# A change to a kernel

A Trainium2 kernel in raw Bass. Each change is traced through the code before it is run; then its result is given, and at the end why.

## The inputs

From the reference program:

~~~python
kernel_name = 'mk_conv_preact_d1_conv_nchw256_988218'
_drawn_inputs = setup_inputs
def setup_inputs(seed: int = 0):
    np.random.seed(seed)
    _w = jnp.asarray
    def _rec_inputs():
        import jax
        import jax.numpy as jnp
        _gk = jax.random.key(seed)
        x = -0.000125 + 0.9999 * jax.random.normal(jax.random.fold_in(_gk, 1), (8, 256, 128, 128), jnp.float32)
        return x
    x = _rec_inputs()
    def _L0_conv_setup():
        import jax, jax.numpy as jnp
        import numpy as np
        B, C, H, W = (8, 256, 128, 128)
        HEADS = 16
        HEADC = C // HEADS
        EPS = 1e-05
        def _layernorm(x, w, b):
            mean = jnp.mean(x, axis=-1, keepdims=True)
            std = jnp.std(x, axis=-1, keepdims=True, ddof=1)
            return (x - mean) / (std + EPS) * w + b
        key = jax.random.key(seed)
        k1, k2 = jax.random.split(key)
        x = jax.random.normal(k1, (B, C, H, W), dtype=jnp.float32)
        w_qkv = jax.random.normal(k2, (3 * C, C), dtype=jnp.float32) * (1.0 / np.sqrt(C))
        b_qkv = jnp.zeros((3 * C,), dtype=jnp.float32)
        kln_w = jnp.ones((HEADS, HEADC), dtype=jnp.float32)
        kln_b = jnp.zeros((HEADS, HEADC), dtype=jnp.float32)
        vln_w = jnp.ones((HEADS, HEADC), dtype=jnp.float32)
        vln_b = jnp.zeros((HEADS, HEADC), dtype=jnp.float32)
        return {'x': x, 'w_qkv': w_qkv, 'b_qkv': b_qkv, 'kln_w': kln_w, 'kln_b': kln_b, 'vln_w': vln_w, 'vln_b': vln_b}
    _L0_conv_all = _L0_conv_setup()
    _L0_conv_in = {k: v for k, v in _L0_conv_all.items() if k in ('w_qkv', 'b_qkv', 'kln_w', 'kln_b', 'vln_w', 'vln_b', )}
    del _L0_conv_all
    return {
        "x": x,
        "L0_conv_w_qkv": _L0_conv_in["w_qkv"],
        "L0_conv_b_qkv": _L0_conv_in["b_qkv"],
        "L0_conv_kln_w": _L0_conv_in["kln_w"],
        "L0_conv_kln_b": _L0_conv_in["kln_b"],
        "L0_conv_vln_w": _L0_conv_in["vln_w"],
        "L0_conv_vln_b": _L0_conv_in["vln_b"],
    }
def setup_inputs(seed=0):
    import zlib
    import numpy as np
    out = dict(_drawn_inputs(seed))
    spreads = {'L0_conv_b_qkv': (0.0, 0.1),
     'L0_conv_kln_w': (1.0, 0.2),
     'L0_conv_kln_b': (0.0, 0.1),
     'L0_conv_vln_w': (1.0, 0.2),
     'L0_conv_vln_b': (0.0, 0.1)}
    factors = {}
    for name, (base, spread) in spreads.items():
        noise = np.random.default_rng([zlib.crc32(name.encode()), seed]).standard_normal(out[name].shape)
        drawn = base * np.exp(spread * noise) if base else spread * noise
        out[name] = jnp.asarray(drawn.astype(out[name].dtype))
    for name, factor in factors.items():
        out[name] = (out[name] * factor).astype(out[name].dtype)
    return out
~~~

## The kernel

This version passes the check below. Parts that the changes do not touch are left out, as marked.

~~~python
from contextlib import ExitStack
import concourse.bass as bass
from concourse import mybir
B, C, H, W = 8, 256, 128, 128
N = H * W
HEADS, D = 16, 16
J = D - 1
P = 128
HALVES = C // P
NG = 32
GROUP = C // NG
PAIR = 2 * 3 * D
PAIRS = HEADS // 2
GN_EPS, LN_EPS = 1e-5, 1e-5
SLOT = 1024
ISLOTS = N // SLOT
SLOTS = ISLOTS + 3
BLOCK = 2048
PARTS = BLOCK // SLOT
BLOCKS = N // BLOCK
QTOK = 512
QUARTERS = BLOCK // QTOK
QPP = QUARTERS // PARTS
IQ = QUARTERS * BLOCKS
TILE = 128
GT = 2
STEPS = BLOCK // (TILE * GT)
SPQ = STEPS // QUARTERS
STOK = TILE * GT
FIRST = 3
LEAD = 4
ISTEPS = STEPS * BLOCKS
KV = 2 * HEADS * J
UNITS = 2 * PARTS
IU = UNITS * BLOCKS
IMAGE_OWN = 9
GRANT = 2
Y_SCALE = 64.0
W_SCALE = 1024.0
M_SCALE = 1024.0
TINY = 1e-30
C_MASK, C_AVG, C_KEPT = 0, 128, 256
C_HEL, C_QG, C_EG, C_QL, C_EL = 256, 316, 348, 380, 508
C_WIDTH = 636
fp32 = mybir.dt.float32
fp16 = mybir.dt.float16
ALU = mybir.AluOpType
ACT = mybir.ActivationFunctionType
AX = mybir.AxisListType
RMAX = bass.bass_isa.ReduceOp.max
def build(nc, x, w_qkv, b_qkv, kln_w, kln_b, vln_w, vln_b, consts, out):
    x_v = x.rearrange("b (a p) h w -> b p a (h w)", p=P)
    out_v = out.rearrange("b (a p) h w -> b p a (h w)", p=P)
    ctx = ExitStack()
    with ctx:
        def sb(name, shape, dt):
            return ctx.enter_context(nc.sbuf_tensor(name, shape, dt))
        def sem(name):
            return ctx.enter_context(nc.semaphore(name))
        ring = sb("ring", [P, SLOTS, HALVES, SLOT], fp32)
# ... lines 61 to 71 left out
        tab = sb("tab", [P, C_KEPT], fp32)
# ... lines 73 to 85 left out
        stats = sb("stats", [P, HALVES, N // 512, 6], fp32)
        chan = sb("chan", [P, HALVES, 2], fp32)
        dev = sb("dev", [P, HALVES], fp32)
# ... lines 89 to 97 left out
        at = [0]
        def setup_room(rows, width):
            at[0] += width
            assert at[0] <= 2 * HALVES * SLOT
            return room[0:rows, at[0] - width:at[0]]
# ... lines 103 to 116 left out
        prod = ctx.enter_context(nc.psum_tensor("prod", [P, 4, 512], fp32))
        acc = ctx.enter_context(nc.psum_tensor("acc", [P, 2, 512], fp32))
        small = ctx.enter_context(nc.psum_tensor("small", [P, 512], fp32))
        hel = tab2[0:PAIR, C_HEL - C_KEPT:C_HEL - C_KEPT + 60].rearrange("p (v x) -> p v x", v=2)
        avg = tab[:, C_AVG:C_AVG + P]
        mask = tab[:, C_MASK:C_MASK + P]
        consts_in = sem("consts_in")
        setup_cleared = sem("setup_cleared")
# ... lines 125 to 128 left out
        setup_wmax = sem("setup_wmax")
        setup_brow = sem("setup_brow")
        setup_rows = sem("setup_rows")
        setup_scale = sem("setup_scale")
        setup_done = sem("setup_done")
        first_in = [sem(f"first_in{i}") for i in range(ISLOTS)]
        refill_in = [sem("refill_in_even"), sem("refill_in_odd")]
        stored = [sem("stored_even"), sem("stored_odd")]
        chan_ready = sem("chan_ready")
        group_sum = sem("group_sum")
        var_ready = sem("var_ready")
        std_ready = sem("std_ready")
        normed_first = sem("normed_first")
        normed = sem("normed")
# ... lines 143 to 161 left out
        added = sem("added")
# ... lines 163 to 165 left out
        stats_done = sem("stats_done")
        carried = {e.engine: sem(f"carried_{n}") for n, e in (("sp", nc.sync), ("act", nc.scalar), ("pool", nc.gpsimd))}
        dve_step = sem("dve_step")
        block = ctx.enter_context(nc.Block())
        def slot(i):
            return ring[:, i % SLOTS:i % SLOTS + 1, :, :] if isinstance(i, int) else \
                ring[:, bass.ds(i % SLOTS, 1), :, :]
        def quarter(b, k, q):
            tok = (q % QPP) * QTOK
            return slot((b * BLOCKS + k) * PARTS + q // QPP)[:, :, :, tok:tok + QTOK]
        def step_of(b, k, j):
            tok = (j * STOK) % SLOT
            return slot((b * BLOCKS + k) * PARTS + j * STOK // SLOT)[:, :, :, tok:tok + STOK]
        def staged(t, j):
            tok = (j % SPQ) * STOK
            return t[:, j // SPQ:j // SPQ + 1, :, tok:tok + STOK]
        def settled(eng):
            eng.sem_inc(carried[eng.engine], 1)
        def images(eng, body):
            with eng.Fori(0, B - 1) as b:
                body(b, True)
            body(B - 1, False)
        def blocks(eng, body):
            body(0, True, False)
            with eng.Fori(1, BLOCKS - 1) as k:
                body(k, False, False)
            body(BLOCKS - 1, False, True)
        @block.sync
        def _(sp):
            for i in range(ISLOTS):
                sp.dma_start(ring[:, i, :, :], x_v[0, :, :, i * SLOT:(i + 1) * SLOT]).then_inc(first_in[i], 16)
            sp.dma_start(ring[:, ISLOTS, :, :], x_v[1, :, :, 0:SLOT]).then_inc(refill_in[0], 16)
            sp.wait_ge(setup_done, 1)
            sp.dma_start(ring[:, ISLOTS + 1, :, :], x_v[1, :, :, SLOT:2 * SLOT]).then_inc(refill_in[1], 16)
            ring_flat = ring[:, :, :, :].rearrange("p s a n -> p (s a n)")
            def slot_at(i):
                return ring_flat[:, bass.ds((i % SLOTS) * (HALVES * SLOT), HALVES * SLOT)]\
                    .rearrange("p (a n) -> p a n", a=HALVES)
            def tokens_at(t, pair, odd):
                o = (pair // (ISLOTS // 2)) * (C * N) + (pair % (ISLOTS // 2)) * (2 * SLOT) + odd * SLOT
                return bass.AP(tensor=t.tensor, offset=o, ap=[[N, P], [P * N, HALVES], [1, SLOT]])
            def store(i, odd):
                sp.wait_ge(added, GRANT + 4 * i + 2 * odd + 2)
                settled(sp)
                sp.dma_start(tokens_at(out, i, odd), slot_at(2 * i + odd)).then_inc(stored[odd], 16)
            def refill(i, odd):
                sp.wait_ge(stored[1 - odd], 16 * (i - ISLOTS // 2))
                sp.wait_ge(refill_in[odd], 16 * (i - ISLOTS // 2))
                settled(sp)
                sp.dma_start(slot_at(2 * i + odd), tokens_at(x, i, odd)).then_inc(refill_in[odd], 16)
            with sp.Fori(0, (B - 1) * ISLOTS // 2 - 1) as i:
                store(i, 0)
                refill(i + ISLOTS // 2 + 1, 0)
                store(i, 1)
                refill(i + ISLOTS // 2 + 1, 1)
            with sp.Fori((B - 1) * ISLOTS // 2 - 1, B * ISLOTS // 2) as i:
                store(i, 0)
                sp.wait_ge(stored[1], 16 * (i + 1))
                settled(sp)
                store(i, 1)
                sp.wait_ge(stored[0], 16 * (i + 1))
                settled(sp)
            sp.wait_ge(stored[0], 16 * (B * ISLOTS // 2))
            sp.wait_ge(stored[1], 16 * (B * ISLOTS // 2 + 1))
        @block.gpsimd
        def _(pool):
            nc.gpsimd.memset(klw, 0.0)
            nc.gpsimd.memset(klb, 0.0).then_inc(setup_cleared, 1)
            pool.wait_ge(setup_wmax, 1)
            nc.gpsimd.partition_all_reduce(amax, wmax[:, 0, :], P, RMAX).then_inc(setup_amax, 1)
            def lows(b, k, j):
                pool.wait_ge(hi_ready, 2 * ISTEPS * b + STEPS * k + j + 1)
                settled(pool)
                nc.gpsimd.tensor_tensor(staged(y_lo, j), step_of(b, k, j), staged(y_hi, j),
                                        ALU.subtract).then_inc(split_ready, 1)
            def lows_again(b, k, q):
                pool.wait_ge(hi_ready, ISTEPS * (2 * b + 1) + STEPS * k + SPQ * (q + 1))
                settled(pool)
                nc.gpsimd.tensor_tensor(y_lo[:, q:q + 1, :, :], quarter(b, k, q),
                                        y_hi[:, q:q + 1, :, :], ALU.subtract).then_inc(split_ready, SPQ)
            def scale_v(n, j):
                pool.wait_ge(inv_ready, n + 1)
                v = kv[:, j % 4, :, HEADS:, 0:J]
                nc.gpsimd.tensor_tensor(v, v, inv_kv[:, j % 4, :, :, None].to_broadcast([P, GT, HEADS, J]),
                                        ALU.mult).then_inc(v_scaled, 1)
            def sigmas(n, j):
                pool.wait_ge(sigma_ready, n + 1)
                s16 = kv[:, j % 4, :, :, J]
                nc.gpsimd.tensor_tensor(s16, sigma[:, j % 4, :, :],
                                        eps_h[:, None, :].to_broadcast([P, GT, 2 * HEADS]),
                                        ALU.add).then_inc(pool_sig, 1)
                pool.wait_ge(pool_sig, n + 1)
                nc.gpsimd.tensor_tensor(sig_kv[:, j % 4, :, :], kv[:, j % 4, :, 0:HEADS, J],
                                        kv[:, j % 4, :, HEADS:, J], ALU.mult).then_inc(sig_kv_ready, 1)
            def image(b, more):
                for j in range(LEAD):
                    lows(b, 0, j)
                def body(k, first, last):
                    n0 = (b * BLOCKS + k) * STEPS
                    for j in range(STEPS):
                        if not (first and j < 2):
                            scale_v(n0 + j - 2, (j - 2) % STEPS)
                        if not (first and j < 1):
                            sigmas(n0 + j - 1, (j - 1) % STEPS)
                        if j + LEAD < STEPS:
                            lows(b, k, j + LEAD)
                        elif not last:
                            lows(b, k + 1, j + LEAD - STEPS)
                    if last:
                        sigmas(n0 + STEPS - 1, STEPS - 1)
                        scale_v(n0 + STEPS - 2, STEPS - 2)
                        scale_v(n0 + STEPS - 1, STEPS - 1)
                blocks(pool, body)
                for q in range(QPP):
                    lows_again(b, 0, q)
                with pool.Fori(0, BLOCKS - 1) as k:
                    for q in range(QUARTERS):
                        if q + QPP < QUARTERS:
                            lows_again(b, k, q + QPP)
                        else:
                            lows_again(b, k + 1, q + QPP - QUARTERS)
                for q in range(QPP, QUARTERS):
                    lows_again(b, BLOCKS - 1, q)
            images(pool, image)
        @block.scalar
        def _(act):
            act.dma_start(tab[:, :], consts[:, 0:C_KEPT]).then_inc(consts_in, 16)
            act.dma_start(tab2, consts[:, C_KEPT:]).then_inc(consts_in, 16)
            with nc.allow_non_contiguous_dma(reason="small parameters"):
# ... lines 295 to 306 left out
            def group_std(b):
                act.wait_ge(var_ready, b + 1)
                nc.scalar.activation(std[:, :], gvar[:, :], ACT.Sqrt).then_inc(std_ready, 1)
            def normalise(b, k, q):
                v = quarter(b, k, q)
                for a in range(HALVES):
                    ins = nc.scalar.activation(v[:, :, a, :], v[:, :, a, :], ACT.Identity,
                                               scale=y_scale[:, a:a + 1], bias=y_shift[:, a:a + 1])
                ins.then_inc(normed, 1)
            def highs(b, k, j, first):
                q = j // SPQ
                if first and q < FIRST:
                    act.wait_ge(normed_first, FIRST * b + q + 1)
                else:
                    act.wait_ge(normed, (IQ - FIRST) * b + QUARTERS * k + q - FIRST + 1)
                if not first:
                    act.wait_ge(projected, ISTEPS * b + STEPS * k + j - STEPS + 1)
                settled(act)
                nc.scalar.activation(staged(y_hi, j), step_of(b, k, j), ACT.Copy).then_inc(hi_ready, 1)
            def highs_again(b, k, q, first):
                if first:
                    act.wait_ge(projected, SPQ * (IQ * b + IQ - QUARTERS + q + 1))
                elif q % QPP == 0:
                    act.wait_ge(half_read, PARTS * (BLOCKS * b + k - 1) + q // QPP + 1)
                else:
                    act.wait_ge(mixed, IU * b + UNITS * (k - 1) + 2 * (q // QPP) + 2)
                settled(act)
                nc.scalar.activation(y_hi[:, q:q + 1, :, :], quarter(b, k, q), ACT.Copy).then_inc(hi_ready, SPQ)
            def squares(n, j, waits):
                act.wait_ge(biased, n + 1)
                if waits:
                    act.wait_ge(summed, n - 1)
                nc.scalar.activation(
                    scratch[:, j % 2, 0:GT * KV].rearrange("p (t h j) -> p t h j", t=GT, j=J),
                    kv[:, j % 4, :, :, 0:J], ACT.Square).then_inc(squared, 1)
            def roots(n, j):
                act.wait_ge(summed, n + 1)
                nc.scalar.activation(sigma[:, j % 4, :, :], sigma[:, j % 4, :, :], ACT.Sqrt,
                                     scale=1.0 / (D - 1)).then_inc(sigma_ready, 1)
            def image(b, more):
                for j in range(LEAD):
                    highs(b, 0, j, True)
                def body(k, first, last):
                    n0 = (b * BLOCKS + k) * STEPS
                    for j in range(STEPS):
                        squares(n0 + j, j, not (first and j < 2))
                        if not (first and j < 1):
                            roots(n0 + j - 1, (j - 1) % STEPS)
                        if j + LEAD < STEPS:
                            highs(b, k, j + LEAD, first)
                        elif not last:
                            highs(b, k + 1, j + LEAD - STEPS, False)
                        if j % SPQ == 0:
                            q = j // SPQ + FIRST
                            if q < QUARTERS:
                                normalise(b, k, q)
                            elif not last:
                                normalise(b, k + 1, q - QUARTERS)
                    if last:
                        roots(n0 + STEPS - 1, STEPS - 1)
                blocks(act, body)
                for q in range(QPP):
                    highs_again(b, 0, q, True)
                act.wait_ge(u_prod, b + 1)
                nc.scalar.activation(u_mat, prod[:, 0:2, 0:C + 1], ACT.Copy).then_inc(u_ready, 1)
                def body_b(k, first, last):
                    for u in range(UNITS):
                        n = IU * b + UNITS * k + u
                        part, half = u // 2, u % 2
                        q = QPP * part + QPP + half
                        if q < QUARTERS:
                            highs_again(b, k, q, first)
                        elif not last:
                            highs_again(b, k + 1, q - QUARTERS, False)
                        if first and u == 0:
                            act.wait_ge(shift_ready, b + 1)
                        act.wait_ge(added, n + 1)
                        settled(act)
                        nc.scalar.activation(
                            scratch[:, half:half + 1, :], slot((b * BLOCKS + k) * PARTS + part)[:, :, half, :],
                            ACT.Identity, scale=x_scale[:, half:half + 1],
                            bias=shift[:, half:half + 1]).then_inc(shifted, 1)
                blocks(act, body_b)
                if more:
                    group_std(b + 1)
            group_std(0)
            images(act, image)
        @block.vector
        def _(dve):
            count = [0, 0]
            def own(ins):
                count[1] += 1
                ins.then_inc(dve_step, 1)
                dve.wait_ge(dve_step, count[0] + count[1])
            def slot_stats(i, k, part, pieces):
                for p in pieces:
                    a, h = p % 2, p // 2
                    at = part * (SLOT // 512) + h
                    o = stats[:, a, k * (BLOCK // 512) + at, :] if isinstance(k, int) else \
                        stats[:, a, bass.ds(k * (BLOCK // 512) + at, 1), :]
                    v = slot(i)[:, 0, a, h * 512:(h + 1) * 512] if isinstance(i, int) else \
                        slot(i)[:, :, a, h * 512:(h + 1) * 512]
                    dve.bn_stats(o, v).then_inc(stats_done, 1)
            def first_stats(slots):
                for i in slots:
                    dve.wait_ge(first_in[i], 16)
                    slot_stats(i, i // PARTS, i % PARTS, range(4))
            dve.memset(ones, 1.0)
            dve.wait_ge(consts_in, 16 * 10)
            qg = tab2[0:PAIR, C_QG - C_KEPT:C_QG - C_KEPT + 32]
            eg = tab2[0:PAIR, C_EG - C_KEPT:C_EG - C_KEPT + 32]
            for t in range(PAIRS):
                own(dve.tensor_scalar(lk[:, t, :], qg, klw[:, t:t + 1], None, ALU.mult))
# ... lines 420 to 430 left out
            for i, bank in enumerate((0, 1, 3)):
                own(dve.tensor_reduce(wmax[:, i, :], prod[:, bank, 0:KV].rearrange("p (h j) -> p h j", j=J),
                                      AX.X, ALU.max, apply_absolute_value=True))
            own(dve.tensor_tensor(wmax[:, 0, :], wmax[:, 0, :], wmax[:, 1, :], ALU.max))
            dve.tensor_tensor(wmax[:, 0, :], wmax[:, 0, :], wmax[:, 2, :], ALU.max).then_inc(setup_wmax, 1)
            dve.wait_ge(act_setup, 2)
            own(dve.tensor_reduce(gl_max[:, 0:2], g_mat[:, :, 0:C], AX.X, ALU.max, apply_absolute_value=True))
            dve.tensor_reduce(gl_max[:, 2:4], l_mat[:, :, :], AX.X, ALU.max, apply_absolute_value=True).then_inc(setup_rows, 1)
            first_stats(range(6, 9))
            dve.wait_ge(setup_scale, 1)
# ... lines 441 to 456 left out
                own(dve.tensor_copy(w_hi[:, a, :], ws))
                own(dve.tensor_tensor(w_lo[:, a, :], ws, w_hi[:, a, :], ALU.subtract))
            own(dve.tensor_tensor(ws.rearrange("p (h j) -> p h j", j=J),
                                  prod[:, 3, 0:KV].rearrange("p (h j) -> p h j", j=J), heads, ALU.mult))
            own(dve.tensor_scalar(bias[:, :], ws, Y_SCALE, None, ALU.mult))
            dve.tensor_copy(gmean[:, :], tab[:, 0:HALVES]).then_inc(added, GRANT)
            dve.tensor_copy(dev[:, :], tab[:, 0:HALVES]).then_inc(stored[1], 16)
            dve.tensor_copy(gvar[:, :], tab[:, 0:HALVES]).then_inc(setup_done, 1)
            def channel_stats(b):
                dve.wait_ge(stats_done, 64 * (b + 1))
                dve.memset(dev[:, :], 0.0)
                for a in range(HALVES):
                    ins = dve.bn_aggr(chan[:, a, :], stats[:, a, :, :])
                ins.then_inc(chan_ready, 1)
            def finish_stats(b):
                dve.wait_ge(group_sum, 2 * b + 1)
                own(dve.tensor_copy(gmean[:, :], small[:, 0:HALVES]))
                own(dve.tensor_tensor(dev[:, :], chan[:, :, 0], gmean[:, :], ALU.subtract))
                own(dve.tensor_tensor(dev2[:, :], dev[:, :], dev[:, :], ALU.mult))
                dve.tensor_tensor(dev[:, :], dev2[:, :], chan[:, :, 1], ALU.add).then_inc(chan_ready, 1)
                dve.wait_ge(group_sum, 2 * b + 2)
                dve.tensor_scalar(gvar[:, :], small[:, 0:HALVES], GN_EPS, None, ALU.add).then_inc(var_ready, 1)
                dve.wait_ge(std_ready, b + 1)
                own(dve.reciprocal(rstd[:, :], std[:, :]))
                own(dve.tensor_scalar(y_scale[:, :], rstd[:, :], Y_SCALE, None, ALU.mult))
                own(dve.scalar_tensor_tensor(y_shift[:, :], gmean[:, :], -1.0, y_scale[:, :], ALU.mult, ALU.mult))
                own(dve.tensor_scalar(x_scale[:, :], std[:, :], 1.0 / Y_SCALE, None, ALU.mult))
            def normalise(b, k, q):
                for a in range(HALVES):
                    v = quarter(b, k, q)[:, :, a, :]
                    ins = dve.tensor_scalar(v, v, gmean[:, a:a + 1], y_scale[:, a:a + 1],
                                            ALU.subtract, ALU.mult)
                ins.then_inc(normed_first, 1)
            def sum_squares(n, j):
                dve.wait_ge(squared, n + 1)
                dve.tensor_reduce(sigma[:, j % 4, :, :],
                                  scratch[:, j % 2, 0:GT * KV].rearrange("p (t h j) -> p t h j", t=GT, j=J),
                                  AX.X, ALU.add).then_inc(summed, 1)
            def add_bias(n, j, waits):
                if waits:
                    dve.wait_ge(kv_done, n - 3)
                dve.wait_ge(projected, n + 1)
                dve.tensor_tensor(
                    kv[:, j % 4, :, :, 0:J],
                    prod[:, 2 * (j % 2):2 * (j % 2) + 2, 0:KV].rearrange("p t (h j) -> p t h j", j=J),
                    bias[:, :].rearrange("p (h j) -> p h j", j=J)[:, None, :, :].to_broadcast([P, GT, 2 * HEADS, J]),
                    ALU.add).then_inc(biased, 1)
            def invert(n, j):
                dve.wait_ge(sig_kv_ready, n + 1)
                dve.reciprocal(kv[:, j % 4, :, HEADS:, J], kv[:, j % 4, :, 0:HEADS, J])
                dve.reciprocal(inv_kv[:, j % 4, :, :], sig_kv[:, j % 4, :, :]).then_inc(inv_ready, 1)
            first_stats(range(9, ISLOTS))
            channel_stats(0)
            finish_stats(0)
            setup_steps = count[1]
            def image(b, more):
                count[0], count[1] = b * IMAGE_OWN + setup_steps, 0
                for q in range(FIRST):
                    normalise(b, 0, q)
                def body(k, first, last):
                    n0 = (b * BLOCKS + k) * STEPS
                    for j in range(STEPS):
                        n = n0 + j
                        add_bias(n, j, not (first and j < 4))
                        if not (first and j < 2):
                            invert(n - 2, (j - 2) % STEPS)
                        if not (first and j < 1):
                            sum_squares(n - 1, (j - 1) % STEPS)
                    if last:
                        sum_squares(n0 + STEPS - 1, STEPS - 1)
                        invert(n0 + STEPS - 2, STEPS - 2)
                        invert(n0 + STEPS - 1, STEPS - 1)
                blocks(dve, body)
                dve.wait_ge(kv_done, ISTEPS * (b + 1))
                dve.tensor_tensor(s_mat, acc[:, :, 0:P],
                                  mask[:, None, :].to_broadcast([P, 2, P]), ALU.mult).then_inc(s_ready, 1)
                dve.wait_ge(m_prod, b + 1)
                m_psum = prod[:, 2, :].rearrange("p (a c) -> p a c", a=HALVES)
                own(dve.tensor_scalar(m_hi[:, :, :], m_psum, M_SCALE, None, ALU.mult))
                dve.scalar_tensor_tensor(m_lo[:, :, :], m_psum, M_SCALE, m_hi[:, :, :], ALU.mult, ALU.subtract)\
                   .then_inc(m_ready, 1)
                own(dve.tensor_tensor(shift[:, :], small[:, 8:8 + HALVES], row_scale[:, :], ALU.mult))
                dve.tensor_tensor(shift[:, :], shift[:, :], gmean[:, :], ALU.add).then_inc(shift_ready, 1)
                def body_b(k, last):
                    for u in range(UNITS):
                        n = IU * b + UNITS * k + u
                        part, half = u // 2, u % 2
                        i = (b * BLOCKS + k) * PARTS + part
                        end = last and part == PARTS - 1
                        if more and half == 0 and end:
                            dve.wait_ge(refill_in[part], 16 * (b * BLOCKS + k + 1))
                            slot_stats(i + ISLOTS, k, part, range(4))
                        if more and half == 1 and end:
                            channel_stats(b + 1)
                        dve.wait_ge(shifted, n + 1)
                        dve.wait_ge(mixed, n + 1)
                        dve.scalar_tensor_tensor(
                            slot(i)[:, :, half, :].rearrange("p s (t n) -> p (s t) n", t=2),
                            prod[:, 2 * half:2 * half + 2, :], out_scale[:, half:half + 1],
                            scratch[:, half, :].rearrange("p (t n) -> p t n", t=2),
                            ALU.mult, ALU.add).then_inc(added, 1)
                        if more and not end:
                            if half == 0:
                                dve.wait_ge(refill_in[part], 16 * (b * BLOCKS + k + 1))
                            slot_stats(i + ISLOTS, k, part, range(2 * half, 2 * half + 2))
                with dve.Fori(0, BLOCKS - 1) as k:
                    body_b(k, False)
                body_b(BLOCKS - 1, True)
                if more:
                    finish_stats(b + 1)
                    assert count[1] == IMAGE_OWN
            images(dve, image)
        @block.tensor
        def _(pe):
            pe.wait_ge(consts_in, 16 * 10)
            pe.wait_ge(setup_lk, 1)
            for t in range(PAIRS):
                for a in range(HALVES):
                    o = prod[:, a, 0:KV].rearrange("p (v x) -> p v x", v=2)[:, :, 30 * t:30 * t + 30]
                    pe.matmul(o, wt[:, t, a * P:(a + 1) * P], hel, start=True, stop=True)
                o = prod[0:1, 2, 0:KV].rearrange("p (v x) -> p v x", v=2)[:, :, 30 * t:30 * t + 30]
                ins = pe.matmul(o, wt[:, t, C:C + 1], hel, start=True, stop=True)
            ins.then_inc(setup_w, 1)
            for t in range(PAIRS):
                r = 32 * (t % 4)
                ins = pe.matmul(acc[r:r + 32, t // 4, 0:C + 1], lk[:, t, :], wt[:, t, :], start=True, stop=True)
            ins.then_inc(setup_g, 1)
            pe.wait_ge(setup_brow, 1)
            pe.matmul(prod[:, 3, 0:KV], ones, brow, start=True, stop=True).then_inc(setup_w, 1)
            pe.wait_ge(setup_rows, 1)
            pe.matmul(small[:, 0:4], mask, gl_max[:, :], start=True, stop=True).then_inc(setup_scale, 1)
            pe.wait_ge(setup_done, 1)
            def group_stats(b):
                pe.wait_ge(chan_ready, 2 * b + 1)
                pe.matmul(small[:, 0:HALVES], avg, chan[:, :, 0], start=True, stop=True).then_inc(group_sum, 1)
                pe.wait_ge(chan_ready, 2 * b + 2)
                pe.matmul(small[:, 0:HALVES], avg, dev[:, :], start=True, stop=True).then_inc(group_sum, 1)
            def accumulate(n, j, start, stop):
                pe.wait_ge(v_scaled, n + 1)
                for t in range(GT):
                    for g in range(2):
                        ins = pe.matmul(acc[:, g, 0:P],
                                        kv[:, j % 4, t, 8 * g:8 * g + 8, :],
                                        kv[:, j % 4, t, HEADS + 8 * g:HEADS + 8 * g + 8, :],
                                        start=start and t == 0, stop=stop and t == GT - 1,
                                        skip_group_check=True)
                ins.then_inc(kv_done, 1)
            def project(n, j):
                for t in range(GT):
                    o = prod[:, 2 * (j % 2) + t, 0:KV]
                    tok = (j % SPQ) * GT * TILE + t * TILE
                    for a in range(HALVES):
                        hi = y_hi[:, j // SPQ, a, tok:tok + TILE]
                        lo = y_lo[:, j // SPQ, a, tok:tok + TILE]
                        pe.matmul(o, hi, w_hi[:, a, :], start=a == 0, stop=False)
                        pe.matmul(o, hi, w_lo[:, a, :], start=False, stop=False)
                        ins = pe.matmul(o, lo, w_hi[:, a, :], start=False, stop=a == HALVES - 1)
                ins.then_inc(projected, 1)
            def image(b, more):
                pe.wait_ge(added, GRANT + IU * b)
                def body(k, first, last):
                    n0 = (b * BLOCKS + k) * STEPS
                    for j in range(STEPS):
                        pe.wait_ge(split_ready, 2 * ISTEPS * b + STEPS * k + j + 1)
                        if not (first and j < 2):
                            pe.wait_ge(biased, n0 + j - 1)
                        project(n0 + j, j)
                        if not (first and j < 3):
                            accumulate(n0 + j - 3, (j - 3) % STEPS, first and j == 3, False)
                    if last:
                        for j in range(STEPS - 3, STEPS):
                            accumulate(n0 + j, j, False, j == STEPS - 1)
                blocks(pe, body)
                pe.wait_ge(s_ready, b + 1)
                pe.wait_ge(biased, ISTEPS * (b + 1))
                for g in range(2):
                    ins = pe.matmul(prod[:, g, 0:C + 1], s_mat[:, g, :], g_mat[:, g, :], start=True, stop=True)
                ins.then_inc(u_prod, 1)
                pe.wait_ge(u_ready, b + 1)
                for g in range(2):
                    for a in range(HALVES):
                        pe.matmul(prod[:, 2, a * C + g * P:a * C + (g + 1) * P],
                                  u_mat[:, g, a * P:(a + 1) * P], l_mat[:, g, :], start=True, stop=True)
                for g in range(2):
                    ins = pe.matmul(small[:, 8 + g:9 + g], l_mat[:, g, :], u_mat[:, g, C:C + 1], start=True, stop=True)
                ins.then_inc(m_prod, 1)
                with pe.Fori(0, BLOCKS) as k:
                    pe.wait_ge(m_ready, b + 1)
                    for u in range(UNITS):
                        part, half = u // 2, u % 2
                        pe.wait_ge(added, IU * b + UNITS * k + u + 1)
                        cols = slice(half * P, (half + 1) * P)
                        for p in range(QPP):
                            q = QPP * part + p
                            if half == 0:
                                pe.wait_ge(split_ready, ISTEPS * (2 * b + 1) + STEPS * k + SPQ * (q + 1))
                            o = prod[:, 2 * half + p, :]
                            for a in range(HALVES):
                                pe.matmul(o, m_hi[:, a, cols], y_hi[:, q, a, :], start=a == 0, stop=False)
                                pe.matmul(o, m_hi[:, a, cols], y_lo[:, q, a, :], start=False, stop=False)
                                ins = pe.matmul(o, m_lo[:, a, cols], y_hi[:, q, a, :], start=False,
                                                stop=a == HALVES - 1)
                            if half == 1 and p == 0:
                                ins.then_inc(half_read, 1)
                        ins.then_inc(mixed, 1)
                if more:
                    group_stats(b + 1)
            group_stats(0)
            images(pe, image)
def _tables():
    import numpy as np
    q = np.zeros((D, J))
    for j in range(J):
        q[:j + 1, j] = 1.0 / np.sqrt((j + 1) * (j + 2))
        q[j + 1, j] = -(j + 1) / np.sqrt((j + 1) * (j + 2))
    t = np.zeros((P, C_WIDTH))
    for h in range(2):
        for kind in range(2):
            r = 48 * h + 16 * (1 + kind)
            t[r:r + D, C_HEL + 30 * kind + J * h:C_HEL + 30 * kind + J * (h + 1)] = q
        t[48 * h:48 * h + D, C_QG + 16 * h:C_QG + 16 * h + J] = q
        t[48 * h:48 * h + D, C_EG + 16 * h + J] = 1.0
    for h in range(8):
        s = slice(16 * h, 16 * h + 16)
        t[16 * h:16 * h + J, C_QL + 16 * h:C_QL + 16 * h + 16] = q.T
        t[16 * h + J, C_EL + 16 * h:C_EL + 16 * h + 16] = 1.0
        t[s, C_MASK + 16 * h:C_MASK + 16 * h + 16] = 1.0 / N
    for g in range(P // GROUP):
        t[GROUP * g:GROUP * (g + 1), C_AVG + GROUP * g:C_AVG + GROUP * (g + 1)] = 1.0 / GROUP
    return t.astype(np.float32)
_INS = ["x", "L0_conv_w_qkv", "L0_conv_b_qkv", "L0_conv_kln_w", "L0_conv_kln_b", "L0_conv_vln_w", "L0_conv_vln_b"]
def kernel(**inputs):
# ... lines 689 to 694 left out
    for name in _INS:
        a = _np.ascontiguousarray(inputs[name])
        arrays[f"in_{name}"] = a
        args.append(nc.dram_tensor(f"in_{name}", a.shape, _mybir.dt.from_np(a.dtype), kind="ExternalInput").ap())
    tables = _tables()
    arrays["in_tables"] = tables
    args.append(nc.dram_tensor("in_tables", tables.shape, fp32, kind="ExternalInput").ap())
    args.append(nc.dram_tensor("out_0", (B, C, H, W), fp32, kind="ExternalOutput").ap())
# ... lines 703 to 706 left out
~~~

## The check

Each version is built for the chip and then run in the instruction-level simulator with its race detector on. The run must end, and the outputs must be finite and agree with the reference within bounds. A version can fail by a data race, a semaphore race, a deadlock, NaN or inf, wrong values, a read of memory that it has not written, or a refusal by the build. The simulator fills memory that was never written with NaN and refuses most reads of bytes that still belong to an earlier tile.

## Change 1, to the kernel above

~~~diff
--- before.py
+++ after.py
@@ -132,8 +132,8 @@
         setup_scale = sem("setup_scale")
         setup_done = sem("setup_done")
         first_in = [sem(f"first_in{i}") for i in range(ISLOTS)]
-        refill_in = [sem("refill_in_even"), sem("refill_in_odd")]
-        stored = [sem("stored_even"), sem("stored_odd")]
+        refill_in = [sem("refill_in_0"), sem("refill_in_1")]
+        stored = [sem("stored_0"), sem("stored_1")]
         chan_ready = sem("chan_ready")
         group_sum = sem("group_sum")
         var_ready = sem("var_ready")
@@ -194,39 +194,42 @@
         def _(sp):
             for i in range(ISLOTS):
                 sp.dma_start(ring[:, i, :, :], x_v[0, :, :, i * SLOT:(i + 1) * SLOT]).then_inc(first_in[i], 16)
-            sp.dma_start(ring[:, ISLOTS, :, :], x_v[1, :, :, 0:SLOT]).then_inc(refill_in[0], 16)
-            sp.wait_ge(setup_done, 1)
-            sp.dma_start(ring[:, ISLOTS + 1, :, :], x_v[1, :, :, SLOT:2 * SLOT]).then_inc(refill_in[1], 16)
+            for i in range(ISLOTS, SLOTS):
+                tok = (i - ISLOTS) * SLOT
+                for half in range(HALVES):
+                    if i == ISLOTS + 1 and half == 0:
+                        sp.wait_ge(setup_done, 1)
+                    if i > ISLOTS:
+                        sp.wait_ge(refill_in[half], 16 * (i - ISLOTS))
+                    sp.dma_start(ring[:, i, half, :], x_v[1, :, half, tok:tok + SLOT]).then_inc(refill_in[half], 16)
             ring_flat = ring[:, :, :, :].rearrange("p s a n -> p (s a n)")
-            def slot_at(i):
-                return ring_flat[:, bass.ds((i % SLOTS) * (HALVES * SLOT), HALVES * SLOT)]\
-                    .rearrange("p (a n) -> p a n", a=HALVES)
-            def tokens_at(t, pair, odd):
-                o = (pair // (ISLOTS // 2)) * (C * N) + (pair % (ISLOTS // 2)) * (2 * SLOT) + odd * SLOT
-                return bass.AP(tensor=t.tensor, offset=o, ap=[[N, P], [P * N, HALVES], [1, SLOT]])
-            def store(i, odd):
-                sp.wait_ge(added, GRANT + 4 * i + 2 * odd + 2)
+            def slot_at(i, half):
+                return ring_flat[:, bass.ds((i % SLOTS) * (HALVES * SLOT) + half * SLOT, SLOT)]
+            def tokens_at(t, i, half):
+                o = (i // ISLOTS) * (C * N) + (i % ISLOTS) * SLOT + half * (P * N)
+                return bass.AP(tensor=t.tensor, offset=o, ap=[[N, P], [1, SLOT]])
+            def store(i, half):
+                sp.wait_ge(added, GRANT + 2 * i + half + 1)
+                if not isinstance(i, int):
+                    settled(sp)
+                sp.dma_start(tokens_at(out, i, half), slot_at(i, half)).then_inc(stored[half], 16)
+            def refill(i, half):
+                sp.wait_ge(stored[half], 16 * (i - SLOTS + 1))
+                sp.wait_ge(refill_in[half], 16 * (i - ISLOTS))
                 settled(sp)
-                sp.dma_start(tokens_at(out, i, odd), slot_at(2 * i + odd)).then_inc(stored[odd], 16)
-            def refill(i, odd):
-                sp.wait_ge(stored[1 - odd], 16 * (i - ISLOTS // 2))
-                sp.wait_ge(refill_in[odd], 16 * (i - ISLOTS // 2))
-                settled(sp)
-                sp.dma_start(slot_at(2 * i + odd), tokens_at(x, i, odd)).then_inc(refill_in[odd], 16)
-            with sp.Fori(0, (B - 1) * ISLOTS // 2 - 1) as i:
-                store(i, 0)
-                refill(i + ISLOTS // 2 + 1, 0)
-                store(i, 1)
-                refill(i + ISLOTS // 2 + 1, 1)
-            with sp.Fori((B - 1) * ISLOTS // 2 - 1, B * ISLOTS // 2) as i:
-                store(i, 0)
-                sp.wait_ge(stored[1], 16 * (i + 1))
-                settled(sp)
-                store(i, 1)
-                sp.wait_ge(stored[0], 16 * (i + 1))
-                settled(sp)
-            sp.wait_ge(stored[0], 16 * (B * ISLOTS // 2))
-            sp.wait_ge(stored[1], 16 * (B * ISLOTS // 2 + 1))
+                sp.dma_start(slot_at(i, half), tokens_at(x, i, half)).then_inc(refill_in[half], 16)
+            for half in range(HALVES):
+                store(0, half)
+            with sp.Fori(1, B * ISLOTS - SLOTS + 1) as i:
+                for half in range(HALVES):
+                    refill(i + SLOTS - 1, half)
+                    store(i, half)
+            with sp.Fori(B * ISLOTS - SLOTS + 1, B * ISLOTS) as i:
+                for half in range(HALVES):
+                    sp.wait_ge(stored[half], 16 * i)
+                    store(i, half)
+            for half in range(HALVES):
+                sp.wait_ge(stored[half], 16 * B * ISLOTS)
         @block.gpsimd
         def _(pool):
             nc.gpsimd.memset(klw, 0.0)
@@ -398,19 +401,27 @@
                 count[1] += 1
                 ins.then_inc(dve_step, 1)
                 dve.wait_ge(dve_step, count[0] + count[1])
-            def slot_stats(i, k, part, pieces):
-                for p in pieces:
-                    a, h = p % 2, p // 2
-                    at = part * (SLOT // 512) + h
-                    o = stats[:, a, k * (BLOCK // 512) + at, :] if isinstance(k, int) else \
-                        stats[:, a, bass.ds(k * (BLOCK // 512) + at, 1), :]
-                    v = slot(i)[:, 0, a, h * 512:(h + 1) * 512] if isinstance(i, int) else \
-                        slot(i)[:, :, a, h * 512:(h + 1) * 512]
+            def half_stats(i, at, half):
+                for h in range(SLOT // 512):
+                    o = stats[:, half, 2 * at + h, :] if isinstance(at, int) else \
+                        stats[:, half, bass.ds(2 * at + h, 1), :]
+                    v = slot(i)[:, 0, half, h * 512:(h + 1) * 512] if isinstance(i, int) else \
+                        slot(i)[:, :, half, h * 512:(h + 1) * 512]
                     dve.bn_stats(o, v).then_inc(stats_done, 1)
+            def early_stats(b, k):
+                i = (b + 1) * ISLOTS + (k - 1) // 2
+                tok = ((k - 1) % 2) * 512
+                slots = ring[:, :, :, :].rearrange("p s a n -> p (s a n)")
+                for half in range(HALVES):
+                    dve.wait_ge(refill_in[half], 16 * (b * ISLOTS + (k - 1) // 2 + 1))
+                    dve.bn_stats(stats[:, half, bass.ds(k - 1, 1), :],
+                                 slots[:, bass.ds(((i % SLOTS) * HALVES + half) * SLOT + tok, 512)])\
+                       .then_inc(stats_done, 1)
             def first_stats(slots):
                 for i in slots:
                     dve.wait_ge(first_in[i], 16)
-                    slot_stats(i, i // PARTS, i % PARTS, range(4))
+                    for half in range(HALVES):
+                        half_stats(i, i, half)
             dve.memset(ones, 1.0)
             dve.wait_ge(consts_in, 16 * 10)
             qg = tab2[0:PAIR, C_QG - C_KEPT:C_QG - C_KEPT + 32]
@@ -460,7 +471,6 @@
                                   prod[:, 3, 0:KV].rearrange("p (h j) -> p h j", j=J), heads, ALU.mult))
             own(dve.tensor_scalar(bias[:, :], ws, Y_SCALE, None, ALU.mult))
             dve.tensor_copy(gmean[:, :], tab[:, 0:HALVES]).then_inc(added, GRANT)
-            dve.tensor_copy(dev[:, :], tab[:, 0:HALVES]).then_inc(stored[1], 16)
             dve.tensor_copy(gvar[:, :], tab[:, 0:HALVES]).then_inc(setup_done, 1)
             def channel_stats(b):
                 dve.wait_ge(stats_done, 64 * (b + 1))
@@ -468,18 +478,19 @@
                 for a in range(HALVES):
                     ins = dve.bn_aggr(chan[:, a, :], stats[:, a, :, :])
                 ins.then_inc(chan_ready, 1)
-            def finish_stats(b):
-                dve.wait_ge(group_sum, 2 * b + 1)
+            def group_mean():
                 own(dve.tensor_copy(gmean[:, :], small[:, 0:HALVES]))
                 own(dve.tensor_tensor(dev[:, :], chan[:, :, 0], gmean[:, :], ALU.subtract))
                 own(dve.tensor_tensor(dev2[:, :], dev[:, :], dev[:, :], ALU.mult))
                 dve.tensor_tensor(dev[:, :], dev2[:, :], chan[:, :, 1], ALU.add).then_inc(chan_ready, 1)
+            def group_scale(b):
                 dve.wait_ge(group_sum, 2 * b + 2)
                 dve.tensor_scalar(gvar[:, :], small[:, 0:HALVES], GN_EPS, None, ALU.add).then_inc(var_ready, 1)
                 dve.wait_ge(std_ready, b + 1)
                 own(dve.reciprocal(rstd[:, :], std[:, :]))
                 own(dve.tensor_scalar(y_scale[:, :], rstd[:, :], Y_SCALE, None, ALU.mult))
                 own(dve.scalar_tensor_tensor(y_shift[:, :], gmean[:, :], -1.0, y_scale[:, :], ALU.mult, ALU.mult))
+            def back_scale():
                 own(dve.tensor_scalar(x_scale[:, :], std[:, :], 1.0 / Y_SCALE, None, ALU.mult))
             def normalise(b, k, q):
                 for a in range(HALVES):
@@ -507,11 +518,15 @@
                 dve.reciprocal(inv_kv[:, j % 4, :, :], sig_kv[:, j % 4, :, :]).then_inc(inv_ready, 1)
             first_stats(range(9, ISLOTS))
             channel_stats(0)
-            finish_stats(0)
+            dve.wait_ge(group_sum, 1)
+            group_mean()
+            group_scale(0)
+            back_scale()
+            normalise(0, 0, 0)
             setup_steps = count[1]
             def image(b, more):
                 count[0], count[1] = b * IMAGE_OWN + setup_steps, 0
-                for q in range(FIRST):
+                for q in range(1, FIRST):
                     normalise(b, 0, q)
                 def body(k, first, last):
                     n0 = (b * BLOCKS + k) * STEPS
@@ -522,6 +537,8 @@
                             invert(n - 2, (j - 2) % STEPS)
                         if not (first and j < 1):
                             sum_squares(n - 1, (j - 1) % STEPS)
+                        if more and not first and not last and j == 3:
+                            early_stats(b, k)
                     if last:
                         sum_squares(n0 + STEPS - 1, STEPS - 1)
                         invert(n0 + STEPS - 2, STEPS - 2)
@@ -537,33 +554,33 @@
                    .then_inc(m_ready, 1)
                 own(dve.tensor_tensor(shift[:, :], small[:, 8:8 + HALVES], row_scale[:, :], ALU.mult))
                 dve.tensor_tensor(shift[:, :], shift[:, :], gmean[:, :], ALU.add).then_inc(shift_ready, 1)
-                def body_b(k, last):
+                def body_b(k, first, last):
                     for u in range(UNITS):
                         n = IU * b + UNITS * k + u
                         part, half = u // 2, u % 2
-                        i = (b * BLOCKS + k) * PARTS + part
+                        at = k * PARTS + part
                         end = last and part == PARTS - 1
-                        if more and half == 0 and end:
-                            dve.wait_ge(refill_in[part], 16 * (b * BLOCKS + k + 1))
-                            slot_stats(i + ISLOTS, k, part, range(4))
-                        if more and half == 1 and end:
-                            channel_stats(b + 1)
+                        if more and end:
+                            if half == 0:
+                                channel_stats(b + 1)
+                            else:
+                                dve.wait_ge(group_sum, 2 * (b + 1) + 1)
+                                group_mean()
+                                group_scale(b + 1)
+                                normalise(b + 1, 0, 0)
                         dve.wait_ge(shifted, n + 1)
                         dve.wait_ge(mixed, n + 1)
                         dve.scalar_tensor_tensor(
-                            slot(i)[:, :, half, :].rearrange("p s (t n) -> p (s t) n", t=2),
+                            slot(b * ISLOTS + at)[:, :, half, :].rearrange("p s (t n) -> p (s t) n", t=2),
                             prod[:, 2 * half:2 * half + 2, :], out_scale[:, half:half + 1],
                             scratch[:, half, :].rearrange("p (t n) -> p t n", t=2),
                             ALU.mult, ALU.add).then_inc(added, 1)
-                        if more and not end:
-                            if half == 0:
-                                dve.wait_ge(refill_in[part], 16 * (b * BLOCKS + k + 1))
-                            slot_stats(i + ISLOTS, k, part, range(2 * half, 2 * half + 2))
-                with dve.Fori(0, BLOCKS - 1) as k:
-                    body_b(k, False)
-                body_b(BLOCKS - 1, True)
+                        if more and not first and not end:
+                            dve.wait_ge(refill_in[half], 16 * (b * ISLOTS + at + 2))
+                            half_stats((b + 1) * ISLOTS + at + 1, at + 1, half)
+                blocks(dve, body_b)
                 if more:
-                    finish_stats(b + 1)
+                    back_scale()
                     assert count[1] == IMAGE_OWN
             images(dve, image)
         @block.tensor
@@ -586,9 +603,10 @@
             pe.wait_ge(setup_rows, 1)
             pe.matmul(small[:, 0:4], mask, gl_max[:, :], start=True, stop=True).then_inc(setup_scale, 1)
             pe.wait_ge(setup_done, 1)
-            def group_stats(b):
+            def mean_over_group(b):
                 pe.wait_ge(chan_ready, 2 * b + 1)
                 pe.matmul(small[:, 0:HALVES], avg, chan[:, :, 0], start=True, stop=True).then_inc(group_sum, 1)
+            def square_over_group(b):
                 pe.wait_ge(chan_ready, 2 * b + 2)
                 pe.matmul(small[:, 0:HALVES], avg, dev[:, :], start=True, stop=True).then_inc(group_sum, 1)
             def accumulate(n, j, start, stop):
@@ -613,10 +631,11 @@
                         ins = pe.matmul(o, lo, w_hi[:, a, :], start=False, stop=a == HALVES - 1)
                 ins.then_inc(projected, 1)
             def image(b, more):
-                pe.wait_ge(added, GRANT + IU * b)
                 def body(k, first, last):
                     n0 = (b * BLOCKS + k) * STEPS
                     for j in range(STEPS):
+                        if first and j < 2:
+                            pe.wait_ge(added, GRANT + IU * b - 1 + j)
                         pe.wait_ge(split_ready, 2 * ISTEPS * b + STEPS * k + j + 1)
                         if not (first and j < 2):
                             pe.wait_ge(biased, n0 + j - 1)
@@ -640,7 +659,7 @@
                 for g in range(2):
                     ins = pe.matmul(small[:, 8 + g:9 + g], l_mat[:, g, :], u_mat[:, g, C:C + 1], start=True, stop=True)
                 ins.then_inc(m_prod, 1)
-                with pe.Fori(0, BLOCKS) as k:
+                def body_b(k, last):
                     pe.wait_ge(m_ready, b + 1)
                     for u in range(UNITS):
                         part, half = u // 2, u % 2
@@ -658,10 +677,16 @@
                                                 stop=a == HALVES - 1)
                             if half == 1 and p == 0:
                                 ins.then_inc(half_read, 1)
+                            if more and last and u == UNITS - 1 and p == 0:
+                                mean_over_group(b + 1)
                         ins.then_inc(mixed, 1)
+                with pe.Fori(0, BLOCKS - 1) as k:
+                    body_b(k, False)
+                body_b(BLOCKS - 1, True)
                 if more:
-                    group_stats(b + 1)
-            group_stats(0)
+                    square_over_group(b + 1)
+            mean_over_group(0)
+            square_over_group(0)
             images(pe, image)
 def _tables():
     import numpy as np
~~~

### Trace

1. The diff, hunk by hunk.
 - `refill_in`, `stored`: two semaphores each, now indexed by channel half rather than slot parity.
 - SP: slots 16, 17 and 18 are preloaded by half. `slot_at`, `tokens_at`, `store` and `refill` work per half. The loops become 1..109 and 110..127, with new final waits.
 - DVE helpers: `slot_stats` becomes `half_stats`, `early_stats` is new, and `first_stats` is rewritten.
 - DVE setup: the artificial `stored[1]` increment goes.
 - `finish_stats` splits into `group_mean`, `group_scale` and `back_scale`.
 - `normalise(0, 0, 0)` moves ahead of `image`, which now starts at q=1.
 - Phase A of DVE calls `early_stats(b, k)` at j == 3 in middle blocks.
 - DVE `body_b`: statistics run one slot ahead, and the group work is interleaved with the last units.
 - PE: `group_stats` is split, the entry wait on `added` moves to j=0 and j=1, and the last block is peeled.

2. Constants: ISLOTS=16, SLOTS=19, STEPS=8, BLOCKS=8, UNITS=4, IU=32, B=8, GRANT=2. Ring slot i covers units 2i and 2i+1. After unit n, `added` is 2+n+1. `store(i, half)` waits for 2+2i+half+1, exactly its own unit. The store never reads an unfinished half.

3. Is one DMA at a time in flight per semaphore? Preloads i=17 and i=18 wait for 16 and 32. `refill(19)` waits for `refill_in` 48, which is three completed loads, and `stored` 16, which is store 0. Store 1 follows that wait. In the tail, i=110 waits for `stored` 1760, which is stores 0..109. The final wait of 2048 is 128 stores. The full increment means that the data landed, as the Trainium skill's DMA page says. Counting is sound, and the removed artificial increment has no remaining user.

4. Are the addresses right? Slot 19 maps to ring slot 0. `tokens_at` gives image i//16, token (i%16)*1024, and half*P*N for the channel half. The DRAM pattern is [P, 1024] against an SBUF slice of [P, 1024]. Both are in bounds, since refills end at 109+18=127.

5. May a half be refilled while someone still reads it? Half 0 of slot i is refilled after its store, and so after `added` of unit 2i. That unit waited for `mixed`, whose matmuls waited on `split_ready` for both quarters of the slot, and for `shifted`. The high and low copies and the shift have therefore read the half. Closed by `dve.wait_ge(mixed, n + 1)` with the `split_ready` wait.
   Preloads of slots 17 and 18 sit behind `setup_done`. The definition of `room` is left out, so the exact bytes of its overlap are not judged.

6. Do the statistics cover each image once? `early_stats` runs for k=1..6 and fills chunks 0..5, which are slots 0, 1 and 2. `body_b` skips k=0. With k=1, part 0, `at`=2 and it reads slot 3; with k=7, part 0, `at`=14 and it reads slot 15. Slots 3..15 are 13 slots of 4 pieces, 52, plus 12 early pieces gives 64. `channel_stats` waits for 64 per image, so coverage is complete.

7. Can the `early_stats` waits be met? It waits for `refill_in[half]` at `16 * (b * ISLOTS + (k - 1) // 2 + 1)`.
 - Image 0: k=1,2 need 16; k=3,4 need 32; k=5,6 need 48. Three slots are preloaded, so all are met.
 - Image 1: k=1,2 need 272 (slot 32), k=3,4 need 288 (slot 33), and k=5,6 need 304 (slot 34).

8. When does SP issue slot 34? `refill(i + SLOTS - 1, half)` reaches 34 at loop trip i=16. The trip's order on the SP queue is:
 - `refill(34, 0)`: waits for `stored[0]` ≥ 256, which is stores 0..15, available after image 0.
 - `store(16, 0)`: waits for `added` ≥ 2+32+1 = 35.
 - `refill(34, 1)`.
 - `store(16, 1)`.
   Trip 15 before it issues `refill(33, 0)`, `store(15, 0)`, `refill(33, 1)` and `store(15, 1)`. Their largest `added` wait is 34, which image 0 reaches. When SP stops at `store(16, 0)`, half 1 has loaded slots 16..33, 18 loads, so `refill_in[1]` is 288.

9. Who raises `added` to 35? Setup gave 2 and image 0's units gave 32, in total 34. The next increment is the first unit of `body_b` in image 1. On the DVE queue this comes after the whole of image 1's phase A. Phase A at k=5, j=3 contains, for half 1, `dve.wait_ge(refill_in[1], 304)`. The value is 288 and its next increment is `refill(34, 1)`, behind `store(16, 0)`.
   The cycle is therefore DVE at `refill_in[1]` ≥ 304, SP at `added` ≥ 35, and back to DVE. `refill_in[1]` has no other writer. Does `more` exclude it? Image 1 runs inside `Fori(0, 7)` with `more` True. Middle blocks are `Fori(1, 7)`, so k=5 is taken. Half 0 is satisfied, because `refill(34, 0)` precedes the blocking store.

10. Does anything stop earlier, at the end of image 0? At unit 30 DVE issues `channel_stats(1)`. PE reaches u=3 once `added` is 32, issues the p=0 matmuls, then waits for `chan_ready` 3, which is already on its way. At unit 31 DVE takes `group_sum` 3 and raises `chan_ready` to 4. PE finishes p=1, increments `mixed`, and issues the second group matmul. ACT's last shift needs `added` 32, then `group_std(1)` takes `var_ready`. No cycle arises here. In the body, statistics after `at` need slot 17+at, which SP issues in trip at-1, behind unit 2(at-1), already added. This closes.

11. Does the early `normalise(1, 0, 0)` race with the last mixing? It runs after the second group matmul, which follows `mixed` of unit 31 on PE. It writes slot 16, whose statistics DVE has finished. PE's project j=0 uses banks 0 and 1 after `added` 33, hence after unit 30 read them. j=1 uses banks 2 and 3 after 34. `own` counts stay at nine per image: two in phase B, then three, three and one. The artificial `normalise` uses no `own`.

12. Weighing: image 0 runs through in order and image 1's first blocks run. The circular wait in steps 8 and 9 then depends on no timing, and it is met on every schedule before any output could be compared. No race or wrong value was found ahead of it. The forecast is a hang in image 1, block 5, with DVE waiting for the half-1 load of slot 34 and SP waiting for the first added unit of that image.

Verdict before the run: it deadlocks (chance of passing: 3 in 100).

### Result

The version deadlocked.

~~~text
DeadlockException: Deadlock detected!
simulate(): machine quiescent with 22 timeline(s) still parked — deadlock:
  Core 0: SP waits for DVE, DVE waits for SP.
  The program has branches, so an instruction said to be still to come may never run.
  Core 0: SP is stuck at I-125 (EventSemaphore, just before kernel.py:215): added (Sem156) is 34 and must be >= 35. DVE I-3319 (TensorScalarPtr, kernel.py:573) adds 1 on each pass of its loop, and DVE is stuck in that loop at I-5721; 23 more instructions would add to it.
  Core 0: DVE is stuck at I-5721 (FusedRegOps, just before kernel.py:417): refill_in_1 (Sem128) is 288 and must be >= 304. SP I-160 (DMACopy, kernel.py:220) adds 16 on each pass of its loop, and SP is stuck in that loop at I-125.
  Core 0: PL is stuck at I-546 (TensorTensor, kernel.py:252): inv_ready (Sem159) is 106 and must be >= 107. DVE I-2977 (Reciprocal, kernel.py:518) adds 1 on each pass of its loop, and DVE is stuck in that loop at I-5721; 47 more instructions would
~~~

## Trying a fix

Step 9 found it: `added` 34 of 35 stops SP in `store(16, 0)`; `refill_in_1` 288 of 304 stops DVE in `early_stats`. The pool's `inv_ready` line only follows. Both halves' refills must precede either store in a trip, since a refill needs only earlier stores.

~~~diff
--- before.py
+++ after.py
@@ -224,4 +224,5 @@
                 for half in range(HALVES):
                     refill(i + SLOTS - 1, half)
+                for half in range(HALVES):
                     store(i, half)
             with sp.Fori(B * ISLOTS - SLOTS + 1, B * ISLOTS) as i:
~~~

In trip 16 `refill(34, 1)` now needs only `stored[1]` 256 and `refill_in[1]` 288, both within image 0's reach, so 304 arrives before SP waits for `added` 35. Each refill still waits for its half's earlier store and load, so neither `stored[half]` nor `refill_in[half]` has two DMAs in flight. Later images repeat the order at trip 16b. The risk is a race or a wrong value after image 1, block 5, which the hang hid. Chance of passing: 88 in 100.

The patched version passed the check.

The run confirms the new order for all eight images in the simulator; the patched version was not run on a chip. It cures the fault and keeps the split by halves and `early_stats`. It gives up an overlap: in trips 1 to 109, `store(i, 0)` now waits until `store(i - 1, 1)` has landed. "must precede" is too strong, since a later `early_stats` wait would also do. "needs only earlier stores" omits the earlier load awaited through `refill_in[half]`. "304 arrives before SP waits" is not what the order gives: the load is issued before that wait, and its increment may arrive while SP waits, which suffices.

## Why change 1 failed

A wait in a queue holds back every instruction behind it, so a load must not be queued behind a store whose grant its consumer gives only after taking that load. The rule follows from the program order of the SP and DVE queues. Before the change DVE waited for refills only in phase B of an image, between units that raise `added`.

By the code the cycle depends on no timing, so a chip would hang too; the Trainium skill's page "Debugging Trainium Hangs" names unsatisfiable semaphore waits as a usual cause.

The trace in hindsight. The trace's forecast was right. Step 9 decided it, on the counts of steps 7 and 8. Step 3's counting holds in the patched version too, and the checker accepted it. Step 5 left the overlap of `room` open because its definition is left out; the passing run reports no fault there, but the printed lines still do not show the exact bytes.

To carry over. When a change moves a wait for a load earlier in a consumer's program, or the load later in its queue, find that load's exact trip on the issuing queue, and check that no wait ahead of it needs an increment the consumer gives only after taking that load, testing each load separately.
